# Reordering the sync queue's per-step loads (stack reloads, next input, residual) and ordering the first stack reloads behind the constant fills

A Trainium2 kernel in raw Bass, reviewed for correctness before it was run.

## The reference

~~~python
import numpy as np
import jax
import jax.numpy as jnp
def _softmax(x, axis=-1):
    return jax.nn.softmax(x, axis=axis)
def _gelu(x):
    return jax.nn.gelu(x, approximate=True)
def _silu(x):
    return jax.nn.silu(x)
def _sigmoid(x):
    return jax.nn.sigmoid(x)
def _layernorm(x, axis=-1, eps=1e-05):
    m = jnp.mean(x, axis=axis, keepdims=True)
    v = jnp.var(x, axis=axis, keepdims=True)
    return (x - m) / jnp.sqrt(v + eps)
def _scatter_add(tgt, idx, src, axis=0):
    return tgt.at[idx].add(src)
def _segment_sum(src, seg, n):
    return jax.ops.segment_sum(src, seg, n)
kernel_name = 'mk_seq_preln_d1_jaxref_r4_785af5'
def setup_inputs(seed: int=0):
    np.random.seed(seed)
    _w = jnp.asarray
    def _L0_attn_setup():
        import jax, jax.numpy as jnp
        import numpy as np
        SEQLEN, K, OLDK, HEADS = (512, 256, 256, 16)
        BASE = 10000.0
        def rope(x):
            t = x.shape[1]
            half = K // 2
            theta = 1.0 / BASE ** (jnp.arange(half, dtype=jnp.float32) / half)
            ang = jnp.arange(t, dtype=jnp.float32)[:, None] * theta[None, :]
            cos, sin = (jnp.cos(ang), jnp.sin(ang))
            xr = x.reshape(x.shape[0], t, half, 2)
            xe, xo = (xr[..., 0], xr[..., 1])
            re = xe * cos - xo * sin
            im = xe * sin + xo * cos
            return jnp.stack([re, im], axis=-1).reshape(x.shape)
        key = jax.random.key(seed)
        ks = jax.random.split(key, 5)
        b = 4
        x = jax.random.normal(ks[0], (b, SEQLEN, OLDK), jnp.float32)
        sc_in = 1.0 / np.sqrt(OLDK).astype(np.float32)
        Wq = jax.random.normal(ks[1], (K, OLDK), jnp.float32) * sc_in
        Wk = jax.random.normal(ks[2], (K, OLDK), jnp.float32) * sc_in
        Wv = jax.random.normal(ks[3], (K, OLDK), jnp.float32) * sc_in
        Wu = jax.random.normal(ks[4], (K, K), jnp.float32) * (1.0 / np.sqrt(K).astype(np.float32))
        bu = jnp.zeros((K,), jnp.float32)
        return {'x': x, 'Wq': Wq, 'Wk': Wk, 'Wv': Wv, 'Wu': Wu, 'bu': bu}
    _L0_attn_in = _L0_attn_setup()
    def _L0_ffn_setup():
        import jax, jax.numpy as jnp
        import numpy as np
        DIM = 256
        def _reference_tuple_inner(x, W_r, W_k, W_v, mu_r, mu_k):
            B, T, C = x.shape
            x_prev = jnp.concatenate([jnp.zeros((B, 1, C), x.dtype), x[:, :-1, :]], axis=1)
            xr = mu_r * x + (1.0 - mu_r) * x_prev
            xk = mu_k * x + (1.0 - mu_k) * x_prev
            r = jax.nn.sigmoid(jnp.einsum('btc,dc->btd', xr, W_r))
            k = jnp.einsum('btc,dc->btd', xk, W_k)
            k_act = jnp.square(jax.nn.relu(k))
            out = r * jnp.einsum('btc,dc->btd', k_act, W_v)
            new_state = x[:, -1, :]
            return (out, new_state)
        key = jax.random.key(seed)
        ks = jax.random.split(key, 6)
        B, T, C = (8, 512, DIM)
        x = jax.random.normal(ks[0], (B, T, C), dtype=jnp.float32)
        s = 1.0 / np.sqrt(C)
        W_r = jax.random.uniform(ks[1], (C, C), jnp.float32, -s, s)
        W_k = jax.random.uniform(ks[2], (C, C), jnp.float32, -s, s)
        W_v = jax.random.uniform(ks[3], (C, C), jnp.float32, -s, s)
        mu_r = jax.random.uniform(ks[4], (C,), jnp.float32)
        mu_k = jax.random.uniform(ks[5], (C,), jnp.float32)
        return {'x': x, 'W_r': W_r, 'W_k': W_k, 'W_v': W_v, 'mu_r': mu_r, 'mu_k': mu_k}
    _L0_ffn_in = _L0_ffn_setup()
    _d = {'L0_attn_x': _L0_attn_in['x'], 'L0_attn_Wq': _L0_attn_in['Wq'], 'L0_attn_Wk': _L0_attn_in['Wk'], 'L0_attn_Wv': _L0_attn_in['Wv'], 'L0_attn_Wu': _L0_attn_in['Wu'], 'L0_attn_bu': _L0_attn_in['bu'], 'L0_ffn_W_r': _L0_ffn_in['W_r'], 'L0_ffn_W_k': _L0_ffn_in['W_k'], 'L0_ffn_W_v': _L0_ffn_in['W_v'], 'L0_ffn_mu_r': _L0_ffn_in['mu_r'], 'L0_ffn_mu_k': _L0_ffn_in['mu_k']}
    _x0 = _d['L0_attn_x']
    _d['L0_attn_x'] = jax.random.normal(jax.random.fold_in(jax.random.key(seed), 1), (32, 512, 256), dtype=_x0.dtype)
    del _x0
    return _d
def reference(L0_attn_x, L0_attn_Wq, L0_attn_Wk, L0_attn_Wv, L0_attn_Wu, L0_attn_bu, L0_ffn_W_r, L0_ffn_W_k, L0_ffn_W_v, L0_ffn_mu_r, L0_ffn_mu_k):
    def _L0_attn_ref(x, Wq, Wk, Wv, Wu, bu):
        import jax, jax.numpy as jnp
        import numpy as np
        SEQLEN, K, OLDK, HEADS = (512, 256, 256, 16)
        BASE = 10000.0
        def rope(x):
            t = x.shape[1]
            half = K // 2
            theta = 1.0 / BASE ** (jnp.arange(half, dtype=jnp.float32) / half)
            ang = jnp.arange(t, dtype=jnp.float32)[:, None] * theta[None, :]
            cos, sin = (jnp.cos(ang), jnp.sin(ang))
            xr = x.reshape(x.shape[0], t, half, 2)
            xe, xo = (xr[..., 0], xr[..., 1])
            re = xe * cos - xo * sin
            im = xe * sin + xo * cos
            return jnp.stack([re, im], axis=-1).reshape(x.shape)
        b, t, _ = x.shape
        h = HEADS
        s = K // h
        q = rope(x @ Wq.T)
        k = rope(x @ Wk.T)
        v = x @ Wv.T
        q = q.reshape(b, t, h, s).transpose(0, 2, 1, 3)
        k = k.reshape(b, t, h, s).transpose(0, 2, 1, 3)
        v = v.reshape(b, t, h, s).transpose(0, 2, 1, 3)
        dot = jnp.einsum('bhqd,bhkd->bhqk', q, k) / jnp.sqrt(jnp.float32(s))
        att = jax.nn.softmax(dot, axis=-1)
        out = jnp.einsum('bhqk,bhkd->bhqd', att, v)
        out = out.transpose(0, 2, 1, 3).reshape(b, t, h * s)
        return out @ Wu.T + bu
    def _L0_ffn_ref(x, W_r, W_k, W_v, mu_r, mu_k):
        import jax, jax.numpy as jnp
        import numpy as np
        DIM = 256
        def _reference_tuple_inner(x, W_r, W_k, W_v, mu_r, mu_k):
            B, T, C = x.shape
            x_prev = jnp.concatenate([jnp.zeros((B, 1, C), x.dtype), x[:, :-1, :]], axis=1)
            xr = mu_r * x + (1.0 - mu_r) * x_prev
            xk = mu_k * x + (1.0 - mu_k) * x_prev
            r = jax.nn.sigmoid(jnp.einsum('btc,dc->btd', xr, W_r))
            k = jnp.einsum('btc,dc->btd', xk, W_k)
            k_act = jnp.square(jax.nn.relu(k))
            out = r * jnp.einsum('btc,dc->btd', k_act, W_v)
            new_state = x[:, -1, :]
            return (out, new_state)
        return _reference_tuple_inner(x, W_r, W_k, W_v, mu_r, mu_k)[0]
    x = L0_attn_x
    x = x + _L0_attn_ref(_layernorm(x, axis=-1), L0_attn_Wq, L0_attn_Wk, L0_attn_Wv, L0_attn_Wu, L0_attn_bu)
    x = x + _L0_ffn_ref(_layernorm(x, axis=-1), L0_ffn_W_r, L0_ffn_W_k, L0_ffn_W_v, L0_ffn_mu_r, L0_ffn_mu_k)
    return x
_drawn_inputs = setup_inputs
def setup_inputs(seed=0):
    import zlib
    import numpy as np
    out = dict(_drawn_inputs(seed))
    spreads = {'L0_attn_bu': (0.0, 0.1)}
    factors = {'L0_ffn_W_r': 3.16, 'L0_ffn_mu_r': 6.411}
    for name, (base, spread) in spreads.items():
        noise = np.random.default_rng([zlib.crc32(name.encode()), seed]).standard_normal(out[name].shape)
        drawn = base * np.exp(spread * noise) if base else spread * noise
        out[name] = jnp.asarray(drawn.astype(out[name].dtype))
    for name, factor in factors.items():
        out[name] = (out[name] * factor).astype(out[name].dtype)
    return out
~~~

## The kernel before

This version passed the check below.

Parts that the change does not touch are left out, as marked.

~~~python
from contextlib import ExitStack
import concourse.bass as bass
from concourse import mybir
ALU = mybir.AluOpType
ACT = mybir.ActivationFunctionType
AX = mybir.AxisListType
F32 = mybir.dt.float32
F32R = mybir.dt.float32r
BF16 = mybir.dt.bfloat16
P = 128
B, T, C = 32, 512, 256
H, D = 16, 16
HALF = D // 2
CB = C // P
TC = T // P
GH = 4
NG = H // GH
UNITS = NG * TC
SCORES = UNITS * GH
LEAD = 7
COPIES = 3
SROWS = COPIES * D
MROWS = 2
PAIRS = H // 2
VW = D + 1
SLOTS = 2
EPS = 1e-5
FIRST, LAST = -3, B + 1
LOOP_FROM, LOOP_PAIRS = 2, 13
CONSTS = 7
LOOP_TO = LOOP_FROM + 2 * LOOP_PAIRS
class Seq:
    def __init__(self, add, i=None):
        self.add, self.i = add, i
    def plus(self, d):
        return Seq(self.add + d, self.i)
    def active(self):
        return self.i is not None or 0 <= self.add < B
    def index(self, eng):
        return self.add if self.i is None else eng.snap(self.i * 2 + self.add)
    def has(self, per, n):
        return self.i is not None or per * self.add + n > 0
    def count(self, per, n):
        if self.i is None:
            return min(max(per * self.add + n, 0), per * B)
        assert per * self.add + n > 0
        return self.i * (2 * per) + (per * self.add + n)
def layer_kernel(nc, x, wq, wk, wv, wu, bu, w_r, w_k, w_v, mu_r, mu_k, cos_t, sin_t, out):
    scratch = nc.dram_tensor("parts_scratch", [2, 2, 2 * D, H * T], F32)
    with ExitStack() as ctx:
        def sb(name, shape, dt=F32):
            return ctx.enter_context(nc.sbuf_tensor(name, shape, dt))
        def sem(name):
            return ctx.enter_context(nc.semaphore(name))
        ident = sb("ident", [P, P])
        WEIGHTS = ("q", "k", "v", "u", "r", "fk", "fv")
        w_hi = {n: sb("w_hi_" + n, [P, CB, C], F32R) for n in WEIGHTS}
        w_lo = {n: sb("w_lo_" + n, [P, CB, C], F32R) for n in WEIGHTS}
        cos_sb = sb("cos_sb", [P, T])
        sin_sb = sb("sin_sb", [P, T])
        bu_sb = sb("bu_sb", [P, C])
        mhalf = sb("mhalf", [P, 2])
        mu_sb = sb("mu_sb", [P, 2, CB])
        q_st = [sb(f"q_st{n}", [P, PAIRS, T], F32R) for n in range(2)]
        k_st = [sb(f"k_st{n}", [P, PAIRS, T], F32R) for n in range(2)]
        v_ext = [sb(f"v_ext{n}", [P, TC, H * VW + 32 - VW]) for n in range(2)]
        probs = sb("probs", [P, SLOTS, GH, T])
        xn = sb("xn", [P, TC, C])
        xnT_hi = sb("xnT_hi", [P, CB, T], F32R)
        xnT_lo = sb("xnT_lo", [P, CB, T], F32R)
        stats1 = sb("stats1", [P, TC, 6])
        mv1 = sb("mv1", [P, TC, 2])
        rs1 = sb("rs1", [P, TC])
        nm1 = sb("nm1", [P, TC])
        ve1 = sb("ve1", [P, TC])
        mean1 = sb("mean1", [P, TC])
        rope_t = sb("rope_t", [P, 2, T])
        parts = sb("parts", [P, 2, 2, 2, T], F32R)
        rot = parts[:, :, 1, :, :].bitcast(F32)
        mx = sb("mx", [P, H * TC])
        mparts = sb("mparts", [GH * TC, MROWS, P], F32R)
        inv = sb("inv", [P, T // 32])
        attn = sb("attn", [P, T])
        attnT = sb("attnT", [P, CB, T])
        y = [sb(f"y{n}", [P, TC, C]) for n in range(2)]
        yn = sb("yn", [P, TC, C])
        ynT = sb("ynT", [P, CB, T + 1])
        sums = ynT[:, 0, 1:T + 1]
        stats2 = sb("stats2", [P, TC, 6])
        mv2 = sb("mv2", [P, TC, 2])
        rs2 = sb("rs2", [P, TC])
        nm2 = sb("nm2", [P, TC])
        ve2 = sb("ve2", [P, TC])
        mean2 = sb("mean2", [P, TC])
        mixT = yn[:, :, :].rearrange("p (o c) d -> p o (c d)", o=CB)
        xrT = sb("xrT", [P, CB, T])
        r_hi = sb("r_hi", [P, CB, T], F32R)
        r_lo = sb("r_lo", [P, CB, T], F32R)
        f_hi = sb("f_hi", [P, CB, T], F32R)
        f_lo = sb("f_lo", [P, CB, T], F32R)
        gate = sb("gate", [P, TC, C])
        st_ps = ctx.enter_context(nc.psum_tensor("st_ps", [P, 2, T], F32))
        s_ps = ctx.enter_context(nc.psum_tensor("s_ps", [P, 2, T], F32))
        pv_ps = ctx.enter_context(nc.psum_tensor("pv_ps", [P, 2, T], F32))
        d_ps = ctx.enter_context(nc.psum_tensor("d_ps", [P, 2, T], F32))
        w_qk_in, w_in, c_in, ident_ok, const_ok = sem("w_qk_in"), sem("w_in"), sem("c_in"), sem("ident_ok"), sem("const_ok")
        wT_ready, w_hi_done, wT_done = sem("wT_ready"), sem("w_hi_done"), sem("wT_done")
        x_in, xres_in, parts_out, stack_in = sem("x_in"), sem("xres_in"), sem("parts_out"), sem("stack_in")
        mrow_in, attn_in, out_stored = sem("mrow_in"), sem("attn_in"), sem("out_stored")
        st_ready, s_ready, pv_done = sem("st_ready"), sem("s_ready"), sem("pv_done")
        xT_ready, qk_ready, v_ready = sem("xT_ready"), sem("qk_ready"), sem("v_ready")
        mt_ready, wu_ready, yT_ready = sem("mt_ready"), sem("wu_ready"), sem("yT_ready")
        k_ready, r_ready, o_ready = sem("k_ready"), sem("r_ready"), sem("o_ready")
        exp_done, xn_done, xnT_done = sem("exp_done"), sem("xn_done"), sem("xnT_done")
        v_done, hi_done = sem("v_done"), sem("hi_done")
        yn_done, ynT_done = sem("yn_done"), sem("ynT_done")
        xnT_split = sem("xnT_split")
        r_hi_done, r_lo_done = sem("r_hi_done"), sem("r_lo_done")
        f_hi_done, f_lo_done = sem("f_hi_done"), sem("f_lo_done")
        a_hi_done, a_lo_done = sem("a_hi_done"), sem("a_lo_done")
        relu_done, tanh_done = sem("relu_done"), sem("tanh_done")
        max_done, msplit = sem("max_done"), sem("msplit")
        ln1_stat, ln2_stat = sem("ln1_stat"), sem("ln2_stat")
        ln1_scale, ln2_scale = sem("ln1_scale"), sem("ln2_scale")
        norm_step, attn_done = sem("norm_step"), sem("attn_done")
        res_done, gated = sem("res_done"), sem("gated")
        qk_done, rope_step = sem("qk_done"), sem("rope_step")
        sub2 = sem("sub2")
        bu_added, diff_done, shift_done = sem("bu_added"), sem("diff_done"), sem("shift_done")
        ksq_done, out_done = sem("ksq_done"), sem("out_done")
        dve_passed, sp_passed = sem("dve_passed"), sem("sp_passed")
        JOBS = [("O", -2, 1, gated, 2, 2), ("V", 1, 0, v_done, 2, 1), ("M", 0, 1, msplit, 8, 4),
                ("V", 1, 1, v_done, 2, 2), ("XT", 2, 0, xnT_split, 2, 1), ("XT", 2, 1, xnT_split, 2, 2),
                ("WU", -1, 0, res_done, 2, 1), ("WU", -1, 1, res_done, 2, 2), ("M", 0, 2, msplit, 8, 6),
                ("Q", 2, 0, qk_done, 4, 1), ("Q", 2, 1, qk_done, 4, 2),
                ("YT", -1, 0, ynT_done, 2, 1), ("YT", -1, 1, ynT_done, 2, 2),
                ("K", 2, 0, qk_done, 4, 3), ("M", 0, 3, msplit, 8, 8), ("K", 2, 1, qk_done, 4, 4),
                ("FK", -1, 0, relu_done, 2, 1), ("FK", -1, 1, relu_done, 2, 2),
                ("R", -1, 0, tanh_done, 2, 1), ("M", 1, 0, msplit, 8, 2), ("R", -1, 1, tanh_done, 2, 2),
                ("O", -1, 0, gated, 2, 1)]
        assert len(JOBS) % 2 == 0
        NUMBER = {(name, n): k for k, (name, _, n, *_) in enumerate(JOBS)}
        BANK = {job: k % 2 for job, k in NUMBER.items()}
        DENSE = ["O1", "V0", "V1", "XT", "WU0", "WU1", "Q0", "Q1", "YT", "K0", "K1", "FK0", "FK1", "R0", "R1", "O0"]
        MAX_T = {1: (0, 1), 5: (0, 2), 9: (0, 3), 13: (1, 0)}
        def bank_reader(b, n):
            while True:
                n -= 2
                if n < 0:
                    n += len(JOBS)
                    b = b.plus(-1)
                if b.i is None and b.add < FIRST:
                    return None
                _, d, _, done, per, k = JOBS[n]
                if b.plus(d).active():
                    return done, b.plus(d).count(per, k)
        def weight_bank(w):
            return (d_ps, st_ps, s_ps, pv_ps)[w // 2][:, w % 2, :]
        def steps(eng, body, first=FIRST):
            for b in range(first, LOOP_FROM):
                body(Seq(b), b % 2)
            with eng.Fori(0, LOOP_PAIRS) as i:
                for par in range(2):
                    body(Seq(LOOP_FROM + par, i), par)
            for b in range(LOOP_TO, LAST + 1):
                body(Seq(b), b % 2)
        def first(s):
            return s.i is None and s.add == 0
        def head_at(p):
            return PAIRS * (p % 2) + p // 2
        def row_max_at(b, u, j):
            n = GH * (u + LEAD) + j
            return (b, n) if n < SCORES else (b.plus(1), n - SCORES)
        def max_place(n):
            pair, half, qc = n // 8, 1 - n % 2, n % 8 // 2
            return half, pair, qc
        block = ctx.enter_context(nc.Block())
        @block.sync
        def _(sp):
            sp.dma_start(xn[:, :, :], x[0].rearrange("(c p) d -> p c d", p=P)).then_inc(x_in, 16)
            for w, src in enumerate((wq, wk, wv, wu, w_r, w_k, w_v)):
                dst, src = probs[:, w // GH, w % GH, :], src.rearrange("(o p) c -> p o c", p=P)
                if WEIGHTS[w] != "u":
                    sp.dma_start(dst.rearrange("p (o c) -> p o c", o=CB), src).then_inc(w_qk_in if w < 2 else w_in, 16)
                    continue
                for e in range(2):
                    for o in range(CB):
                        sp.dma_start(dst.rearrange("p (o i e c) -> p o i e c", o=CB, i=CB, e=2)[:, :, o, e, :],
                                     src.rearrange("p o (e i c) -> p o e i c", e=2, i=CB)[:, :, e, o, :]).then_inc(w_in, 16)
            sp.dma_start(cos_sb[:, :], cos_t).then_inc(c_in, 16)
            sp.dma_start(sin_sb[:, :], sin_t).then_inc(c_in, 16)
            sp.dma_start(bu_sb[:, :], bu.rearrange("(a c) -> a c", a=1).to_broadcast([P, C])).then_inc(c_in, 16)
            for n, mu in enumerate((mu_r, mu_k)):
                for o in range(CB):
                    sp.dma_start(mu_sb[:, n, o:o + 1],
                                 mu[o * P:(o + 1) * P].rearrange("(p a) -> p a", a=1)).then_inc(c_in, 16)
            def carry_wait(b):
                if b.i is not None:
                    sp.sem_inc(sp_passed, 1)
            def step(b, par):
                def store_out():
                    s = b.plus(-2)
                    if s.active():
                        n = s.index(sp)
                        sp.wait_ge(out_done, s.count(2, 2))
                        carry_wait(b)
                        sp.dma_start(out[n].rearrange("(c p) d -> p c d", p=P),
                                     gate[:, :, :]).then_inc(out_stored, 16)
                def load_stacks(go):
                    s = b.plus(1)
                    if not s.active():
                        return
                    if go == 0:
                        sp.wait_ge(parts_out, s.count(32, 32))
                        carry_wait(b)
                        if b.plus(-1).has(SCORES, SCORES):
                            sp.wait_ge(st_ready, b.plus(-1).count(SCORES, SCORES))
                    n = 1 - par
                    for half in range(2):
                        row, cols = 64 * half, slice(half * PAIRS * T, (half + 1) * PAIRS * T)
                        src_q, src_k = scratch[n, 0][:, cols], scratch[n, 1][:, cols]
                        twice = bass.AP(src_q.tensor, src_q.offset, [[H * T, D], [0, 2], [1, PAIRS * T]])
                        both = bass.AP(src_k.tensor, src_k.offset, [[H * T, D], [D * H * T, 2], [1, PAIRS * T]])
                        if go == 0:
                            pieces = ((q_st[n], row, 2 * D, twice), (k_st[n], row, 2 * D, both))
                        else:
                            pieces = ((q_st[n], row + 2 * D, D, src_q[D:2 * D]), (k_st[n], row + 2 * D, D, src_k[0:D]))
                        for dst, at, count, src in pieces:
                            sp.dma_start(dst[at:at + count, :, :].bitcast(F32).rearrange("p h t -> p (h t)"),
                                         src).then_inc(stack_in, 16)
                def move_attn(s, g):
                    if not s.active():
                        return
                    sp.wait_ge(attn_done, s.count(4, g + 1))
                    carry_wait(b)
                    if g == 0:
                        if s.plus(-1).has(2, 2):
                            sp.wait_ge(wu_ready, s.plus(-1).count(2, 2))
                    for j in range(GH):
                        row = P * (g // 2) + 64 * (j % 2) + D * (2 * (g % 2) + j // 2)
                        sp.dma_start(attnT[row % P:row % P + D, row // P, :],
                                     attn[32 * j:32 * j + D, :]).then_inc(attn_in, 16)
                def move_max(s, g):
                    if not s.active():
                        return
                    sp.wait_ge(msplit, s.count(8, 2 * g + 2))
                    dst = q_st[(s.add) % 2]
                    for half in range(2):
                        for m in range(MROWS):
                            row = 64 * half + SROWS + m
                            sp.dma_start(dst[row:row + 1, 2 * g:2 * g + 2, :].bitcast(F32)
                                         .rearrange("p h (c t) -> p (h c) t", c=TC),
                                         mparts[half * 2 * TC:(half + 1) * 2 * TC, m, :].bitcast(F32)).then_inc(mrow_in, 16)
                def load_residual():
                    if b.active():
                        n = b.index(sp)
                        if b.plus(-2).has(2, 2):
                            sp.wait_ge(out_done, b.plus(-2).count(2, 2))
                        carry_wait(b)
                        sp.dma_start(y[par][:, :, :], x[n].rearrange("(c p) d -> p c d", p=P)).then_inc(xres_in, 16)
                def load_x():
                    s = b.plus(3)
                    if s.active():
                        n = s.index(sp)
                        sp.wait_ge(xT_ready, b.plus(2).count(2, 2))
                        carry_wait(b)
                        sp.dma_start(xn[:, :, :], x[n].rearrange("(c p) d -> p c d", p=P)).then_inc(x_in, 16)
                def store_parts(s, half, t):
                    if s.active():
                        sp.wait_ge(sub2, s.count(2, t + 1))
                        carry_wait(b)
                        if s.plus(-2).has(128, 128):
                            sp.wait_ge(stack_in, s.plus(-2).count(128, 128))
                        sp.dma_start(scratch[half, t].rearrange("(k r i) (h c) -> (i h) (k r) c", k=2, r=2, h=H),
                                     parts[:, t, :, :, :].bitcast(F32).rearrange("p k r c -> p (k r) c")).then_inc(parts_out, 16)
                move_attn(b.plus(-1), 3)
                move_max(b, 1)
                store_out()
                store_parts(b.plus(1), 1 - par, 1)
                load_stacks(0)
                load_x()
                load_residual()
                move_max(b, 2)
                load_stacks(1)
                move_attn(b, 0)
                move_max(b, 3)
                move_attn(b, 1)
                move_max(b.plus(1), 0)
                move_attn(b, 2)
                store_parts(b.plus(2), par, 0)
            steps(sp, step, FIRST + 1)
            sp.wait_ge(out_stored, 16 * B)
        @block.gpsimd
        def _(pool):
            nc.gpsimd.memset(ident[:, :], 0.0).then_inc(ident_ok, 1)
            pool.wait_ge(ident_ok, 1)
            nc.gpsimd.affine_select(out=ident[:, :], in_=ident[:, :], compare_op=ALU.not_equal, fill=1.0, base=0,
                                    pattern=[[-1, P]], channel_multiplier=1).then_inc(ident_ok, 1)
            pool.wait_ge(ident_ok, 2)
            nc.gpsimd.memset(mhalf[:, :], -0.5).then_inc(const_ok, 1)
            pool.wait_ge(const_ok, 1)
            def step(b, par):
                def finish():
                    s = b.plus(-2)
                    if s.active():
                        for n in range(2):
                            pool.wait_ge(gated, s.count(2, n + 1))
                            t = gate[:, 2 * n:2 * n + 2, :]
                            nc.gpsimd.tensor_tensor(t, t, y[par][:, 2 * n:2 * n + 2, :], ALU.add).then_inc(out_done, 1)
                def add_bu():
                    s = b.plus(-1)
                    if s.active():
                        pool.wait_ge(xres_in, s.count(16, 16))
                        nc.gpsimd.tensor_tensor(y[1 - par][:, :, :], y[1 - par][:, :, :],
                                                bu_sb[:, :].rearrange("p (a c) -> p a c", a=1)
                                                .to_broadcast([P, TC, C]), ALU.add).then_inc(bu_added, 1)
                def rope_mults(t, r):
                    s = b.plus(2)
                    if s.active() and not first(s):
                        k = 6 * t + 2 * r
                        pool.wait_ge(qk_done, s.count(4, 2 * t + r + 1))
                        if r == 0:
                            if s.plus(-1).has(32, 32):
                                pool.wait_ge(parts_out, s.plus(-1).count(32, 32))
                            nc.gpsimd.tensor_tensor(rot[:, t, 1, :], rope_t[:, 0, :], sin_sb[:, :],
                                                    ALU.mult).then_inc(rope_step, 1)
                            nc.gpsimd.tensor_tensor(rot[:, t, 0, :], rope_t[:, 0, :], cos_sb[:, :],
                                                    ALU.mult).then_inc(rope_step, 1)
                        else:
                            pool.wait_ge(rope_step, s.count(12, k))
                            nc.gpsimd.tensor_tensor(rope_t[:, 0, :], rope_t[:, 1, :], cos_sb[:, :],
                                                    ALU.mult).then_inc(rope_step, 1)
                            pool.wait_ge(rope_step, s.count(12, k + 1))
                            nc.gpsimd.tensor_tensor(rope_t[:, 1, :], rope_t[:, 1, :], sin_sb[:, :],
                                                    ALU.mult).then_inc(rope_step, 1)
                def rope_sums(t):
                    s = b.plus(2)
                    if s.active() and not first(s):
                        pool.wait_ge(rope_step, s.count(12, 6 * t + 3))
                        nc.gpsimd.tensor_tensor(rot[:, t, 1, :], rot[:, t, 1, :], rope_t[:, 0, :],
                                                ALU.add).then_inc(rope_step, 1)
                        pool.wait_ge(rope_step, s.count(12, 6 * t + 4))
                        nc.gpsimd.tensor_tensor(rot[:, t, 0, :], rot[:, t, 0, :], rope_t[:, 1, :],
                                                ALU.subtract).then_inc(rope_step, 1)
                def low_parts(t):
                    s = b.plus(2)
                    if s.active() and not first(s):
                        pool.wait_ge(hi_done, s.count(2, t + 1))
                        nc.gpsimd.tensor_tensor(parts[:, t, 1, :, :], rot[:, t, :, :], parts[:, t, 0, :, :],
                                                ALU.subtract).then_inc(sub2, 1)
                def difference(o):
                    s = b.plus(-1)
                    if s.active():
                        pool.wait_ge(ynT_done, s.count(2, o + 1))
                        if s.plus(-1).has(2, o + 1):
                            pool.wait_ge(r_lo_done, s.plus(-1).count(2, o + 1))
                        nc.gpsimd.tensor_tensor(xrT[:, o, :], ynT[:, o, 1:T + 1], ynT[:, o, 0:T],
                                                ALU.subtract).then_inc(diff_done, 1)
                def low_r(o):
                    s = b.plus(-1)
                    if s.active():
                        pool.wait_ge(r_hi_done, s.count(2, o + 1))
                        nc.gpsimd.tensor_tensor(r_lo[:, o, :], xrT[:, o, :], r_hi[:, o, :],
                                                ALU.subtract).then_inc(r_lo_done, 1)
                def low_a(o):
                    s = b.plus(-1)
                    if s.active():
                        pool.wait_ge(a_hi_done, s.count(2, o + 1))
                        nc.gpsimd.tensor_tensor(f_lo[:, o, :], attnT[:, o, :], f_hi[:, o, :],
                                                ALU.subtract).then_inc(a_lo_done, 1)
                def low_f(k, o):
                    s = b.plus(-1)
                    if s.active():
                        pool.wait_ge(f_hi_done, s.count(4, 2 * k + o + 1))
                        nc.gpsimd.tensor_tensor(f_lo[:, o, :], mixT[:, o, :], f_hi[:, o, :],
                                                ALU.subtract).then_inc(f_lo_done, 1)
                def scales(s, n, stat, scale, ve, mean, rs, nm):
                    if s.active():
                        a, z = 2 * n, 2 * n + 2
                        pool.wait_ge(stat, s.count(6, 3 * n + 3))
                        nc.gpsimd.tensor_tensor(rs[:, a:z], ve[:, a:z], mhalf[:, :], ALU.pow).then_inc(scale, 1)
                        pool.wait_ge(scale, s.count(4, 2 * n + 1))
                        nc.gpsimd.tensor_tensor(nm[:, a:z], mean[:, a:z], rs[:, a:z], ALU.mult).then_inc(scale, 1)
                def square(o):
                    s = b.plus(-1)
                    if s.active():
                        pool.wait_ge(relu_done, s.count(2, o + 1))
                        nc.gpsimd.tensor_tensor(mixT[:, o, :], mixT[:, o, :], mixT[:, o, :], ALU.mult).then_inc(ksq_done, 1)
                finish()
                add_bu()
                low_a(0)
                low_a(1)
                for n in range(2):
                    scales(b.plus(-1), n, ln2_stat, ln2_scale, ve2, mean2, rs2, nm2)
                rope_mults(0, 0)
                rope_mults(0, 1)
                rope_sums(0)
                difference(0)
                difference(1)
                low_f(0, 0)
                low_f(0, 1)
                rope_mults(1, 0)
                low_r(0)
                rope_mults(1, 1)
                square(0)
                low_r(1)
                scales(b.plus(3), 0, ln1_stat, ln1_scale, ve1, mean1, rs1, nm1)
                low_parts(0)
                square(1)
                low_f(1, 0)
                low_f(1, 1)
                scales(b.plus(3), 1, ln1_stat, ln1_scale, ve1, mean1, rs1, nm1)
                rope_sums(1)
                low_parts(1)
            step(Seq(FIRST), FIRST % 2)
            for n in range(2):
                pool.wait_ge(const_ok, 3 * n + 1)
                nc.gpsimd.memset(v_ext[n][:, :, :], 1.0).then_inc(const_ok, 1)
                for half in range(2):
                    pool.wait_ge(const_ok, 3 * n + 2 + half)
                    nc.gpsimd.memset(k_st[n][64 * half + 32:64 * half + 64, :, :].bitcast(F32), 1.0).then_inc(const_ok, 1)
            pool.wait_ge(const_ok, 7)
            nc.gpsimd.memset(ynT[:, :, 0:1], 0.0).then_inc(const_ok, 1)
            pool.wait_ge(const_ok, 8)
            pool.wait_ge(c_in, 16 * CONSTS)
            steps(pool, step, FIRST + 1)
        @block.scalar
        def _(act):
            def step(b, par):
                def v_evac(n):
                    s = b.plus(1)
                    if s.active():
                        act.wait_ge(v_ready, s.count(2, n + 1))
                        if b.plus(-1).has(UNITS, UNITS):
                            act.wait_ge(pv_done, b.plus(-1).count(UNITS, UNITS))
                        nc.scalar.activation(
                            v_ext[1 - par][:, 2 * n:2 * n + 2, 0:H * VW].rearrange("p c (h d) -> p c h d", h=H)[:, :, :, 0:D],
                            d_ps[:, BANK["V", n], :].rearrange("p (c h d) -> p c h d", c=2, h=H), ACT.Copy).then_inc(v_done, 1)
                def xT_evac(n):
                    s = b.plus(2)
                    if s.active():
                        act.wait_ge(xT_ready, s.count(2, n + 1))
                        if s.plus(-1).has(2, 2):
                            act.wait_ge(v_ready, s.plus(-1).count(2, 2))
                        nc.scalar.activation(xnT_hi[:, n, :], d_ps[:, BANK["XT", n], :], ACT.Copy).then_inc(xnT_done, 1)
                def yT_evac(n):
# ... lines 447 to 547 left out
        def _(dve):
            def turned_weight(w, name):
# ... lines 550 to 560 left out
                for block, dst in places(w_hi[name]):
                    nc.vector.tensor_scalar(dst, block, scale, None, ALU.mult).then_inc(w_hi_done, 1)
                dve.wait_ge(w_hi_done, 4 * w + 4)
                for (block, dst), (_, high) in zip(places(w_lo[name]), places(w_hi[name])):
                    for r in range(2) if name in ("q", "k") else (slice(None),):
                        ins = nc.vector.scalar_tensor_tensor(out=dst[:, r], in0=block[:, r], scalar=scale,
                                                             in1=high[:, r], op0=ALU.mult, op1=ALU.subtract)
                ins.then_inc(wT_done, 1)
            def step(b, par):
# ... lines 570 to 576 left out
                def split_max(s, g, half):
# ... lines 578 to 580 left out
                    if half == 0:
                        dve.wait_ge(mt_ready, s.count(4, g + 1))
                        if s.has(64 * NG, 64 * g):
                            dve.wait_ge(mrow_in, s.count(64 * NG, 64 * g))
                        nc.vector.tensor_scalar(mparts[:, 0, :], m, -1.0, None, ALU.mult).then_inc(msplit, 1)
                    else:
                        dve.wait_ge(msplit, s.count(8, 2 * g + 1))
                        nc.vector.scalar_tensor_tensor(out=mparts[:, 1, :], in0=m, scalar=-1.0, in1=mparts[:, 0, :],
                                                       op0=ALU.mult, op1=ALU.subtract).then_inc(msplit, 1)
                def normalise(s, g, stage):
# ... lines 591 to 593 left out
                    if stage == 0:
                        dve.wait_ge(pv_done, s.count(UNITS, TC * (g + 1)))
                        if s.has(NG, g):
                            dve.wait_ge(attn_done, s.count(NG, g))
                        if g == 1 and s.plus(-1).has(4, 4):
                            dve.wait_ge(shift_done, s.plus(-1).count(4, 4))
                        nc.vector.transpose(sums, pv_ps[:, g % 2, :]).then_inc(norm_step, 1)
# ... lines 601 to 612 left out
                def residual(n):
# ... lines 614 to 619 left out
                    t = y[1 - par][:, 2 * n:2 * n + 2, :].rearrange("p c d -> p (c d)")
                    nc.vector.tensor_tensor(t, d_ps[:, BANK["WU", n], :], t, ALU.add).then_inc(res_done, 1)
                def layer_stats(s, n, stage, done, src, stats, mv, ve, nm, used):
                    a, z = 2 * n, 2 * n + 2
# ... lines 624 to 635 left out
                    if s.plus(-1).has(4, 4):
                        dve.wait_ge(used, s.plus(-1).count(4, 4))
                    nc.vector.tensor_scalar(ve[:, a:z], mv[:, a:z, 1], EPS, None, ALU.add)
                    nc.vector.tensor_scalar(nm[:, a:z], mv[:, a:z, 0], -1.0, None, ALU.mult).then_inc(done, 1)
                def stats1_of(n, stage):
                    s = b.plus(3)
# ... lines 642 to 657 left out
                def shift(n, o):
# ... lines 659 to 665 left out
                    nc.vector.scalar_tensor_tensor(out=dst[:, o, :], in0=xrT[:, o, :], in1=ynT[:, o, 0:T],
                                                   scalar=mu_sb[:, n, o:o + 1], op0=ALU.mult,
                                                   op1=ALU.add).then_inc(shift_done, 1)
                def gate_v(s, n):
                    if s.active():
# ... lines 671 to 673 left out
                        nc.vector.scalar_tensor_tensor(out=t, in0=t, scalar=1.0, in1=d_ps[:, BANK["O", n], :],
                                                       op0=ALU.add, op1=ALU.mult).then_inc(gated, 1)
                def first_rope(t):
                    if not first(b.plus(2)):
# ... lines 678 to 686 left out
                    nc.vector.tensor_tensor(rope_t[:, 1, :], rope_t[:, 1, :], sin_sb[:, :], ALU.mult).then_inc(rope_step, 1)
                    nc.vector.tensor_tensor(rot[:, t, 1, :], rot[:, t, 1, :], rope_t[:, 0, :], ALU.add).then_inc(rope_step, 1)
                    dve.wait_ge(rope_step, k + 4)
                    nc.vector.tensor_tensor(rot[:, t, 0, :], rot[:, t, 0, :], rope_t[:, 1, :],
# ... lines 691 to 736 left out
        def _(pe):
# ... lines 738 to 749 left out
            def step(b, par):
                def score_T(u, j):
# ... lines 752 to 755 left out
                    row, slot = 64 * (p % 2), p // 2
                    if c == 0 and j == 0:
                        pe.wait_ge(mrow_in, b.count(64 * NG, 64 * (g + 1)))
                    if b.has(SCORES, n - 1):
# ... lines 760 to 763 left out
                def score(u, j):
# ... lines 765 to 767 left out
                    half, slot, qc = max_place(n)
                    row, at = 64 * half, s.add % 2
                    if n == 0:
                        pe.wait_ge(stack_in, s.count(128, 128))
# ... lines 772 to 777 left out
                def values(s, half, u):
# ... lines 779 to 782 left out
                    if u == 0:
                        pe.wait_ge(v_done, s.count(2, 2))
                    if c == 0 and s.has(3 * NG, 3 * g - 5):
                        pe.wait_ge(norm_step, s.count(3 * NG, 3 * g - 5))
                    for j in range(GH):
# ... lines 788 to 791 left out
                def open_bank(name, n):
                    free = bank_reader(b, NUMBER[name, n])
                    if free is not None:
                        pe.wait_ge(free[0], free[1])
                    return d_ps[:, BANK[name, n], :]
# ... lines 797 to 811 left out
                def products(bank, w, x, first, last):
                    for k, (a, z) in enumerate(((0, 0), (0, 1), (1, 0))):
                        ins = nc.tensor.matmul(bank, w[a], x[z], start=first and k == 0, stop=last and k == 2)
                    return ins
                def channel_rows(s, name, n, i, w, src, src_done, per, k, done):
# ... lines 817 to 877 left out
            pe.wait_ge(wT_done, 4)
            pe.wait_ge(const_ok, 8)
            steps(pe, step, -1)
_INS = ["L0_attn_x", "L0_attn_Wq", "L0_attn_Wk", "L0_attn_Wv", "L0_attn_Wu", "L0_attn_bu",
        "L0_ffn_W_r", "L0_ffn_W_k", "L0_ffn_W_v", "L0_ffn_mu_r", "L0_ffn_mu_k"]
def kernel(**inputs):
# ... lines 884 to 887 left out
    theta = (np.float32(1.0) / np.float32(10000.0) ** (np.arange(half, dtype=np.float32) / np.float32(half))).astype(np.float32)
    angle = np.arange(T, dtype=np.float32)[None, :] * theta[:, None]
    order = np.arange(half).reshape(H, HALF).T.reshape(-1)
    tables = {"cos": np.cos(angle)[order].astype(np.float32), "sin": np.sin(angle)[order].astype(np.float32)}
    nc = bacc.Bacc("TRN2", target_bir_lowering=False, num_devices=1)
    arrays, args = {}, []
    for name, a in [(n, inputs[n]) for n in _INS] + list(tables.items()):
        a = np.ascontiguousarray(a)
        arrays[f"in_{name}_dram"] = a
        args.append(nc.dram_tensor(f"in_{name}_dram", a.shape, mybir.dt.from_np(a.dtype), kind="ExternalInput").ap())
    args.append(nc.dram_tensor("out_0_dram", (B, T, C), F32, kind="ExternalOutput").ap())
# ... lines 899 to 902 left out
~~~

## The change

Each step's sync queue now issues both halves of the q/k stack reload before the next input tile and the residual, because the row-max scores need the stacks about nine units into the step while the residual is needed later. `load_x` moves behind `load_stacks(1)`, and `load_residual` moves behind `move_attn(b, 0)`. In the new order the first stack reloads no longer sit behind `load_x`'s wait. An explicit wait on `const_ok` therefore keeps them behind the fill of ones in `k_st`.

~~~diff
--- before.py
+++ after.py
@@ -209,8 +209,10 @@
                 def load_stacks(go):
                     s = b.plus(1)
                     if not s.active():
                         return
+                    if b.i is None and b.add <= 0:
+                        sp.wait_ge(const_ok, 7)
                     if go == 0:
                         sp.wait_ge(parts_out, s.count(32, 32))
                         carry_wait(b)
                         if b.plus(-1).has(SCORES, SCORES):
@@ -277,13 +279,13 @@
                 move_max(b, 1)
                 store_out()
                 store_parts(b.plus(1), 1 - par, 1)
                 load_stacks(0)
-                load_x()
-                load_residual()
                 move_max(b, 2)
                 load_stacks(1)
+                load_x()
                 move_attn(b, 0)
+                load_residual()
                 move_max(b, 3)
                 move_attn(b, 1)
                 move_max(b.plus(1), 0)
                 move_attn(b, 2)
~~~

## The check

The check is the build for the chip, then a run in the instruction-level simulator with its race detector on. The run must end, and the outputs must be finite and agree with the reference within bounds. The ways it can end:

A. it passes
B. a data race: two accesses to the same memory (SBUF, PSUM or DRAM) that nothing orders, a PSUM bank conflict among them
C. a semaphore race: a wait that different increments can meet, or an increment or clear that is not ordered with a wait and can change what the wait sees
D. deadlock or hang: instructions wait on each other for ever, whether the build finds the cycle, the simulator stops, or the run times out
E. NaN or inf turns up in an output or on the way
F. wrong values: finite, but they differ from the reference by more than the check allows
G. a read of memory that was never written or still holds another tile's data, or an access out of bounds
H. the build refuses the kernel: no space, an operand or instruction that the hardware rules do not allow, or a check of the builder such as low-precision accumulation
I. the chip stops the program with an error

## The review, before the run

The change alters only the order of DMAs on the sync queue and adds one wait. The questions are which orderings the old sequence gave for free, and whether a later issue can close a cycle.

**`k_st` fill against `load_stacks(1)`.** The gpsimd engine fills rows `64*half+32 : 64*half+64` of both `k_st` buffers with 1.0. `load_stacks(1)` writes rows `row+32 : row+48` of the same buffers. At b=-1 the old order put this DMA behind `load_x`'s wait for `xT_ready` of sequence 1. That wait depends on `scales` in pool step -2, after the fills.

The replacement is `sp.wait_ge(const_ok, 7)`. The increments are `mhalf` 1, `v_ext0` 2, `k_st0` 3 and 4, `v_ext1` 5, `k_st1` 6 and 7, `ynT` 8. Seven therefore means that all four `k_st` fills are complete. Pool waits for each count before its next fill, so no other set of increments can satisfy the wait.

The guard `b.i is None and b.add <= 0` covers b=-1 (buffer 0) and b=0 (buffer 1). At b=1 the go-0 wait on `st_ready` for sequence 0 applies, and PE entered its steps from -1 on after `pe.wait_ge(const_ok, 8)`. Rows 0 to 31 are outside the fill, and the visible code writes `q_st` only by DMA.

**Can `const_ok` block SP for ever?** Before the fills, pool runs only step -3. Its one active part is `scales` for sequence 0, which needs `ln1_stat` from the x[0] load issued first on SP. There is no cycle.

**`load_x` moved behind `move_max(b, 2)`.** It now also needs `msplit >= 8b+6`. Job M2 runs at unit 5 and XT at unit 3, so the input leaves about two units later. A deadlock needs some engine to wait for `x_in` of b+3 before producing that `msplit`.

- PE does not, because XT of b+3 runs in step b+1.
- Pool does not, because `scales(b.plus(3), 0, ...)` follows `square(0)`, which needs FK0 at unit 11.
- DVE's call order is not shown. `stats1_of` would have to precede `split_max(b, 2)`, although its consumer on pool comes around unit 12. This is the place deserving least trust.

The `xn` overwrite is still guarded by `xT_ready` count (2,2) of b+2.

**`load_residual` moved behind `move_attn(b, 0)`.** It now follows `attn_done` for group 0 and `wu_ready` of b-1. Neither needs y of sequence b, because `add_bu` and `residual` in step b work on b-1. The consumer is `add_bu` in step b+1.

`y[par]` is still free because `out_done` of b-2 is waited for, already in `store_out`. The `xres_in` count becomes safer. `wu_ready` of b-1 needs `low_a`, which pool issues after its own `xres_in` wait for b-1. At b≥1 two residual loads therefore cannot both feed one pending wait.

**Orderings that consumers inherited.** `stack_in` and `mrow_in` no longer carry `xT_ready` of b+2 directly. For b≥0 both DMAs follow `msplit` 8b+6, whose transpose is behind XT in PE order. At b=-1 only `stack_in` is affected. Its PE reader at unit 9 is already past its own XT.

**Stack reuse.** The go-0 waits on `parts_out` and `st_ready` still precede both halves. Between the halves only `move_max(b, 2)` runs, and it writes the other `q_st` buffer, rows 48 and 49 (plus 64). Each sequence still gives 8×16=128 on `stack_in`.

**Loop and ends.** `carry_wait` moves with its helper, so increments of `sp_passed` per trip are unchanged. The new wait is emitted only in unrolled steps, where two consecutive waits already occur (b=1 in `load_stacks`). The last `load_x` is at b=28 and the last `load_residual` at b=31; both still run.

**Numerics, layouts, space.** Addresses, shapes and dtypes are unchanged. No new buffer or semaphore is allocated.

Chances: A 0.90, B 0.03, C 0.01, D 0.04, E 0.005, F 0.005, G 0.005, H 0.004, I 0.001.

Forecast: A.

## The result

The version passed the check. It also gave the right result on a Trainium2 chip.

## An earlier try

An earlier version of this change failed with a data race:

~~~text
RaceCondition: Single-core race (core 0)
WRITE(k_st0) without proper synchronization with prior op WRITE(k_st0) which is Pool instruction #14, but this WRITE is only synchronized with Pool instructions through #12. The current op is SDMA packets on HWDGE queue of SP (qSPDynamicHW) engines 0,1,2,3,4,5,6,7,8,9,10,11,12,13,14,15 (#26 on engine 0).
Prior Instruction I-722 :  PL Memset wait:S[const_ok]>=2 out=[dt.float32@k_st0_set+131072:[[4096, 32], [1, 4096]]] mode=Const constant=1065353216  update:S[const_ok]++1
Current Instruction I-82 :  SP DMACopy out=[dt.float32@k_st0_set+131072:[[4096, 16], [1, 4096]]] in=[dt.float32@parts_scratch_set+262144:[[8192, 16], [1, 4096]]] queue=qSPDynamicHW mode=Copy oob_is_err=True cce_op=AluOpType.bypass single_packet=False ant_dge_precooked=True  update:S[stack_in]+=16
~~~

From that version to this one:

~~~diff
--- before.py
+++ after.py
@@ -204,18 +204,20 @@
                         n = s.index(sp)
                         sp.wait_ge(out_done, s.count(2, 2))
                         carry_wait(b)
                         sp.dma_start(out[n].rearrange("(c p) d -> p c d", p=P),
                                      gate[:, :, :]).then_inc(out_stored, 16)
                 def load_stacks(go):
                     s = b.plus(1)
                     if not s.active():
                         return
+                    if b.i is None and b.add <= 0:
+                        sp.wait_ge(const_ok, 7)
                     if go == 0:
                         sp.wait_ge(parts_out, s.count(32, 32))
                         carry_wait(b)
                         if b.plus(-1).has(SCORES, SCORES):
                             sp.wait_ge(st_ready, b.plus(-1).count(SCORES, SCORES))
                     n = 1 - par
                     for half in range(2):
                         row, cols = 64 * half, slice(half * PAIRS * T, (half + 1) * PAIRS * T)
                         src_q, src_k = scratch[n, 0][:, cols], scratch[n, 1][:, cols]
~~~

## Which parts matter

Each of these was run through the same check:

- the change without its part at lines 213 to 213 (from `if go == 0:`) of the kernel before: failed with a data race ("RaceCondition: Single-core race (core 0) / WRITE(k_st0) without proper synchronization with prior op WRITE(k_st0) which is Pool instruction #14, but this WRITE is only synchronized with Pool instructions through #12. The current op is SDMA packets on HWDGE queue of SP (qSPDynamicHW) engines 0,1,2,3,4,5,6,7,8,9,10,11,12,13,14,15 (#26 on engine 0). / Prior Instruction I-722 :  PL Memset wait:S[const_ok]>=2 out=[dt.float32@k_st0_set+131072:[[4096, 32], [1, 4096]]] mode=Const constant=1065353216  update:S[const_ok]++1")
- the change without its part at lines 281 to 286 (from `load_x()`) of the kernel before: passed the check

## Why

**The fill of ones against the stack reload.** This is the one place where a run shows that the reorder needs something added. Pool fills `k_st[n][64 * half + 32:64 * half + 64, :, :]` with 1.0. `load_stacks(1)` later writes `row + 2 * D` for `D` partitions of the same buffer, which is rows 32 to 47 and 96 to 111. Both are writes, on two engines.

In the old order SP reached `load_stacks(1)` only after `load_x` had passed `sp.wait_ge(xT_ready, b.plus(2).count(2, 2))`. At b=-1 that is sequence 1. `JOBS` puts its XT in PE's step -1, and PE enters its steps from -1 on behind `pe.wait_ge(const_ok, 8)`. The fills were therefore finished, though nothing in `load_stacks` said so. `load_stacks(0)` stands before `load_x` in both orders, but it writes rows 0 to 31 and 64 to 95, outside the fill.

Moving `load_x` below `load_stacks(1)` removes that cover. The earlier try did this without a new wait and failed: `WRITE(k_st0) without proper synchronization with prior op WRITE(k_st0)`. The addresses agree. Offset 131072 over 4096 elements per partition is row 32. The Memset covers 32 partitions and the DMA 16. The source offset 262144 is `scratch[0, 1]`, so the buffer index is 0 and `par` is 1. The first such step with an active sequence is b=-1. The change with its wait left out fails with the same report.

**The value 7.** `const_ok` reaches 1 at `mhalf`, 2 at `v_ext[0]`, 3 and 4 at `k_st[0]`, 5 at `v_ext[1]`, 6 and 7 at `k_st[1]`, and 8 at `ynT`. Pool waits for each value before the next fill, so 7 means that all four `k_st` fills are complete. A wait for 2 would have ordered only `mhalf` and `v_ext[0]`, and the same race would remain (not run). Four would cover `k_st[0]` but not `k_st[1]` (not run).

**The new wait cannot hold SP for ever.** Before the fills Pool runs `step(Seq(FIRST), FIRST % 2)`, whose active part is `scales` for sequence 0. That needs the statistics of x[0], whose load is SP's first instruction. The version with only the wait and the old DMA order also passed.

**The later `load_x`.** It now also stands behind `move_max(b, 2)`, which waits for `msplit` 8b+6. A hang through that wait would need that `msplit` to depend on x of sequence b+3. XT of that sequence runs one step later, and Pool's `scales(b.plus(3), ...)` comes late in its step. DVE's call order is left out above, so here the passing run decides. The overwrite of `xn` is still behind `xT_ready`.

**The later `load_residual`.** It still waits for `out_done` of b-2 before it writes `y[par]`. The new predecessor `move_attn(b, 0)` needs nothing from y of sequence b, because `add_bu` and `residual` in step b use sequence b-1.

**Between the two halves of the reload.** Only `move_max(b, 2)` runs there. It writes `q_st[(s.add) % 2]` with s=b, while the reload uses index `1 - par`.

**Not settled.** The guard emits the wait in both calls of `load_stacks` at b=-1 and at b=0. No run shows whether the waits after the first are needed; SP has already waited for 7 in `load_stacks(0)` at b=-1. No run with a smaller count is shown. No timing is shown, so the gain from the new order is unknown.

## On a chip

The version gave the right result on a Trainium2 chip, so nothing about its correctness is left open for the runs made. The page "DMA: Bandwidth & Descriptors" of the Trainium skill warns that two DMAs in flight on one semaphore can meet a wait early. For the stack reload the code waits for the full 128 per sequence on `stack_in`, and nothing shown says how much slack the chip's timing left or whether the new order is faster.

## The review in hindsight

The review was right, and the deciding step was its first: it asked which orderings the old sequence gave for free. It named the rows that the fill and `load_stacks(1)` share, saw that `load_x`'s wait had kept them apart, and counted `const_ok` up to 7. The earlier try confirms that account on the same buffer and rows.

Its chain for the old order went through `scales` in Pool's step -2. A shorter one was on the page: PE enters its steps from -1 on behind `pe.wait_ge(const_ok, 8)`, and XT of sequence 1 belongs to step -1. The review used that line only for b=1. This changes nothing in the result.

Its place of least trust was DVE's call order, which could have closed a cycle through `msplit`. Those lines are left out above, and the passing run answers the doubt. The review kept a small chance of deadlock for it, which was fair.

## What to carry to other kernels

When a DMA is moved past another instruction on the same queue, take whichever of the two now comes earlier, list every wait that used to stand before it and no longer does, and ask which accesses those waits ordered by accident. Check one-time fills first: a constant written by another engine may be ordered with the first reload only through an unrelated wait. If an explicit wait replaces it, count the semaphore value fill by fill, and confirm that the engine doing the fills can reach that value without anything that the waiting queue issues after the wait.
